# Clearing the two hop accumulation tables in seven paced pieces instead of one transfer each

A Trainium2 kernel in raw Bass, reviewed for correctness before it was run.

## The reference

~~~python
import numpy as np
import jax
import jax.numpy as jnp
def _softmax(x, axis=-1):
    return jax.nn.softmax(x, axis=axis)
def _gelu(x):
    return jax.nn.gelu(x, approximate=True)
def _silu(x):
    return jax.nn.silu(x)
def _sigmoid(x):
    return jax.nn.sigmoid(x)
def _layernorm(x, axis=-1, eps=1e-05):
    m = jnp.mean(x, axis=axis, keepdims=True)
    v = jnp.var(x, axis=axis, keepdims=True)
    return (x - m) / jnp.sqrt(v + eps)
def _scatter_add(tgt, idx, src, axis=0):
    return tgt.at[idx].add(src)
def _segment_sum(src, seg, n):
    return jax.ops.segment_sum(src, seg, n)
kernel_name = 'mk_gnn_preln_d4_gnn_r64_25ff53'
def setup_inputs(seed: int=0):
    np.random.seed(seed)
    _w = jnp.asarray
    def _rec_inputs():
        import jax
        import jax.numpy as jnp
        _gk = jax.random.key(seed)
        x = -0.000202 + 1 * jax.random.normal(jax.random.fold_in(_gk, 1), (100000, 64), jnp.float32)
        src = jax.random.randint(jax.random.fold_in(_gk, 2), (50000,), 0, 100000, jnp.int32)
        dst = jax.random.randint(jax.random.fold_in(_gk, 3), (50000,), 0, 100000, jnp.int32)
        _o = jnp.argsort(dst, stable=True)
        src = src[_o]
        dst = dst[_o]
        edge_attr_32 = 0.000216709 + 1.00012 * jax.random.normal(jax.random.fold_in(_gk, 12), (50000, 32), jnp.float32)
        edge_weight = jax.random.uniform(jax.random.fold_in(_gk, 14), (50000,), jnp.float32, 0.0, 1)
        return (x, src, dst, edge_attr_32, edge_weight)
    x, src, dst, edge_attr_32, edge_weight = _rec_inputs()
    def _L0_gnn_setup():
        import jax, jax.numpy as jnp
        import numpy as np
        N_NODES = 100000
        def _spmm(edge_index, edge_weight, x):
            dst, src = (edge_index[0], edge_index[1])
            msgs = edge_weight[:, None] * x[src]
            return jax.ops.segment_sum(msgs, dst, num_segments=N_NODES)
        key = jax.random.key(seed)
        k1, k2, k3, k4 = jax.random.split(key, 4)
        N, E, D = (N_NODES, 50000, 64)
        features = jax.random.normal(k1, (N, D), dtype=jnp.float32)
        edge_weight = jax.random.uniform(k2, (E,), dtype=jnp.float32)
        dst = jax.random.randint(k3, (E,), 0, N)
        src = jax.random.randint(k4, (E,), 0, N)
        edge_index = jnp.stack([dst, src]).astype(jnp.int64)
        return {'features': features, 'edge_weight': edge_weight, 'edge_index': edge_index, 'degree': 2}
    _L0_gnn_all = _L0_gnn_setup()
    _L0_gnn_in = {k: v for k, v in _L0_gnn_all.items() if k in ()}
    del _L0_gnn_all
    def _L1_gnn_setup():
        import jax, jax.numpy as jnp
        import numpy as np
        N = 100000
        M = 25000
        IN_C = 64
        OUT_C = 64
        key = jax.random.key(seed)
        k1, k2, k3 = jax.random.split(key, 3)
        x = jax.random.normal(k1, (N, IN_C), dtype=jnp.float32)
        edge_index = jax.random.randint(k2, (2, M), 0, N, dtype=jnp.int64)
        limit = np.sqrt(6.0 / (IN_C + OUT_C))
        W = jax.random.uniform(k3, (IN_C, OUT_C), dtype=jnp.float32, minval=-limit, maxval=limit)
        b = jnp.zeros((OUT_C,), dtype=jnp.float32)
        return {'x': x, 'edge_index': edge_index, 'W': W, 'b': b}
    _L1_gnn_all = _L1_gnn_setup()
    _L1_gnn_in = {k: v for k, v in _L1_gnn_all.items() if k in ('W', 'b')}
    del _L1_gnn_all
    def _L2_gnn_setup():
        import jax, jax.numpy as jnp
        import numpy as np
        N_NODES = 100000
        N_EDGES = 25000
        DIM = 64
        key = jax.random.key(seed)
        k1, k2, k3, k4 = jax.random.split(key, 4)
        x = jax.random.normal(k1, (N_NODES, DIM), dtype=jnp.float32)
        edge_index = jax.random.randint(k2, (2, N_EDGES), 0, N_NODES, dtype=jnp.int64)
        W1 = jax.random.normal(k3, (DIM, DIM), dtype=jnp.float32) * 0.05
        b1 = jnp.zeros((DIM,), dtype=jnp.float32)
        W2 = jax.random.normal(k4, (DIM, DIM), dtype=jnp.float32) * 0.05
        b2 = jnp.zeros((DIM,), dtype=jnp.float32)
        return {'x': x, 'edge_index': edge_index, 'W1': W1, 'b1': b1, 'W2': W2, 'b2': b2}
    _L2_gnn_all = _L2_gnn_setup()
    _L2_gnn_in = {k: v for k, v in _L2_gnn_all.items() if k in ('W1', 'b1', 'W2', 'b2')}
    del _L2_gnn_all
    def _L3_gnn_setup():
        import jax, jax.numpy as jnp
        import numpy as np
        N_NODES = 50000
        N_EDGES = 12500
        D_NODE = 64
        D_EDGE = 32
        D_HID = 128
        def _mlp(x, W1, b1, W2, b2):
            return jax.nn.relu(x @ W1 + b1) @ W2 + b2
        key = jax.random.key(seed)
        ks = jax.random.split(key, 12)
        inp = {'nodes': jax.random.normal(ks[0], (N_NODES, D_NODE), dtype=jnp.float32), 'row': jax.random.randint(ks[1], (N_EDGES,), 0, N_NODES, dtype=jnp.int32), 'col': jax.random.randint(ks[2], (N_EDGES,), 0, N_NODES, dtype=jnp.int32), 'edge_features': jax.random.normal(ks[3], (N_EDGES, D_EDGE), dtype=jnp.float32)}
        d_in_msg = 2 * D_NODE + D_EDGE
        inp['mW1'] = jax.random.normal(ks[4], (d_in_msg, D_HID), dtype=jnp.float32) / np.sqrt(d_in_msg)
        inp['mb1'] = jnp.zeros((D_HID,), dtype=jnp.float32)
        inp['mW2'] = jax.random.normal(ks[5], (D_HID, D_NODE), dtype=jnp.float32) / np.sqrt(D_HID)
        inp['mb2'] = jnp.zeros((D_NODE,), dtype=jnp.float32)
        d_in_upd = 2 * D_NODE
        inp['uW1'] = jax.random.normal(ks[6], (d_in_upd, D_HID), dtype=jnp.float32) / np.sqrt(d_in_upd)
        inp['ub1'] = jnp.zeros((D_HID,), dtype=jnp.float32)
        inp['uW2'] = jax.random.normal(ks[7], (D_HID, D_NODE), dtype=jnp.float32) / np.sqrt(D_HID)
        inp['ub2'] = jnp.zeros((D_NODE,), dtype=jnp.float32)
        return inp
    _L3_gnn_all = _L3_gnn_setup()
    _L3_gnn_in = {k: v for k, v in _L3_gnn_all.items() if k in ('mW1', 'mb1', 'mW2', 'mb2', 'uW1', 'ub1', 'uW2', 'ub2')}
    del _L3_gnn_all
    return {'x': x, 'src': src, 'dst': dst, 'edge_attr_32': edge_attr_32, 'edge_weight': edge_weight, 'L1_gnn_W': _L1_gnn_in['W'], 'L1_gnn_b': _L1_gnn_in['b'], 'L2_gnn_W1': _L2_gnn_in['W1'], 'L2_gnn_b1': _L2_gnn_in['b1'], 'L2_gnn_W2': _L2_gnn_in['W2'], 'L2_gnn_b2': _L2_gnn_in['b2'], 'L3_gnn_mW1': _L3_gnn_in['mW1'], 'L3_gnn_mb1': _L3_gnn_in['mb1'], 'L3_gnn_mW2': _L3_gnn_in['mW2'], 'L3_gnn_mb2': _L3_gnn_in['mb2'], 'L3_gnn_uW1': _L3_gnn_in['uW1'], 'L3_gnn_ub1': _L3_gnn_in['ub1'], 'L3_gnn_uW2': _L3_gnn_in['uW2'], 'L3_gnn_ub2': _L3_gnn_in['ub2']}
def reference(x, src, dst, edge_attr_32, edge_weight, L1_gnn_W, L1_gnn_b, L2_gnn_W1, L2_gnn_b1, L2_gnn_W2, L2_gnn_b2, L3_gnn_mW1, L3_gnn_mb1, L3_gnn_mW2, L3_gnn_mb2, L3_gnn_uW1, L3_gnn_ub1, L3_gnn_uW2, L3_gnn_ub2):
    import jax
    import jax.numpy as jnp
    def _L0_gnn_ref(features, edge_weight, edge_index, degree):
        import jax, jax.numpy as jnp
        import numpy as np
        N_NODES = 100000
        def _spmm(edge_index, edge_weight, x):
            dst, src = (edge_index[0], edge_index[1])
            msgs = edge_weight[:, None] * x[src]
            return jax.ops.segment_sum(msgs, dst, num_segments=N_NODES)
        x = features
        for _ in range(degree):
            x = _spmm(edge_index, edge_weight, x)
        return x
    def _L1_gnn_ref(x, edge_index, W, b):
        import jax, jax.numpy as jnp
        import numpy as np
        N = 100000
        M = 25000
        IN_C = 64
        OUT_C = 64
        h = x @ W
        n = x.shape[0]
        row, col = (edge_index[0], edge_index[1])
        loop = jnp.arange(n, dtype=edge_index.dtype)
        row = jnp.concatenate([row, loop])
        col = jnp.concatenate([col, loop])
        w = jnp.ones(row.shape[0], dtype=h.dtype)
        deg = jax.ops.segment_sum(w, col, num_segments=n)
        deg_inv_sqrt = deg ** (-0.5)
        deg_inv_sqrt = jnp.where(jnp.isinf(deg_inv_sqrt), 0.0, deg_inv_sqrt)
        norm = deg_inv_sqrt[row] * w * deg_inv_sqrt[col]
        msgs = norm[:, None] * h[row]
        out = jax.ops.segment_sum(msgs, col, num_segments=n)
        return out + b
    def _L2_gnn_ref(x, edge_index, W1, b1, W2, b2):
        import jax, jax.numpy as jnp
        import numpy as np
        N_NODES = 100000
        N_EDGES = 25000
        DIM = 64
        src = edge_index[0]
        dst = edge_index[1]
        agg = jax.ops.segment_sum(x[src], dst, num_segments=x.shape[0])
        h = x + agg
        h = jax.nn.relu(h @ W1.T + b1)
        out = h @ W2.T + b2
        return out
    def _L3_gnn_ref(nodes, row, col, edge_features, mW1, mb1, mW2, mb2, uW1, ub1, uW2, ub2):
        import jax, jax.numpy as jnp
        import numpy as np
        N_NODES = 50000
        N_EDGES = 12500
        D_NODE = 64
        D_EDGE = 32
        D_HID = 128
        def _mlp(x, W1, b1, W2, b2):
            return jax.nn.relu(x @ W1 + b1) @ W2 + b2
        msg_in = jnp.concatenate([nodes[row], nodes[col], edge_features], axis=-1)
        messages = _mlp(msg_in, mW1, mb1, mW2, mb2)
        aggregated = jax.ops.segment_sum(messages, col, num_segments=nodes.shape[0])
        upd_in = jnp.concatenate([nodes, aggregated], axis=-1)
        return _mlp(upd_in, uW1, ub1, uW2, ub2)
    edge_index = jnp.stack([src, dst])
    h = jnp.maximum(_layernorm(x, axis=-1), 0.0)
    x = x + _L0_gnn_ref(h, edge_weight, edge_index, 2)
    h = jnp.maximum(_layernorm(x, axis=-1), 0.0)
    x = x + _L1_gnn_ref(h, edge_index, L1_gnn_W, L1_gnn_b)
    h = jnp.maximum(_layernorm(x, axis=-1), 0.0)
    x = x + _L2_gnn_ref(h, edge_index, L2_gnn_W1, L2_gnn_b1, L2_gnn_W2, L2_gnn_b2)
    h = jnp.maximum(_layernorm(x, axis=-1), 0.0)
    x = x + _L3_gnn_ref(h, src, dst, edge_attr_32, L3_gnn_mW1, L3_gnn_mb1, L3_gnn_mW2, L3_gnn_mb2, L3_gnn_uW1, L3_gnn_ub1, L3_gnn_uW2, L3_gnn_ub2)
    return x
_drawn_inputs = setup_inputs
def setup_inputs(seed=0):
    import zlib
    import numpy as np
    out = dict(_drawn_inputs(seed))
    spreads = {'L1_gnn_b': (0.0, 0.1),
     'L2_gnn_b1': (0.0, 0.37),
     'L2_gnn_b2': (0.0, 0.1),
     'L3_gnn_mb1': (0.0, 0.361),
     'L3_gnn_mb2': (0.0, 0.1),
     'L3_gnn_ub1': (0.0, 0.1),
     'L3_gnn_ub2': (0.0, 0.1)}
    factors = {}
    for name, (base, spread) in spreads.items():
        noise = np.random.default_rng([zlib.crc32(name.encode()), seed]).standard_normal(out[name].shape)
        drawn = base * np.exp(spread * noise) if base else spread * noise
        out[name] = jnp.asarray(drawn.astype(out[name].dtype))
    for name, factor in factors.items():
        out[name] = (out[name] * factor).astype(out[name].dtype)
    return out
~~~

## The kernel before

This version passed the check below.

Parts that the change does not touch are left out, as marked.

~~~python
from contextlib import ExitStack
import concourse.bass as bass
from concourse import mybir
P = 128
N = 100000
E = 50000
D = 64
DE = 32
DH = 128
EC = -(-E // P)
T = EC + 1
ELAST = E - (P - 1) * EC
G = 14
U = T // G
STEPS = U // 2
NU = -(-N // (P * G))
DSTEPS = NU // 2
BETWEEN = 2
W = G * D
HB = G // 2
C = D + 1
ROWS = P * T
PIECES = 25
KEYS = 3 + EC
SC = 1000
SG = 17
SCALE = 1.0 / (1 << 16)
BIG = float(1 << 20)
SPLIT = 16
EDGE_LOADS = 17
ATTR_ROWS = 400
EPS = 1e-5
assert G == 14 and T % (2 * G) == 0 and NU % 4 == 0 and W % P == 0
assert EC % SG == 0 and E % SC == 0 and E < 1 << 16 and E % ATTR_ROWS == 0
F32 = mybir.dt.float32
I32 = mybir.dt.int32
BF16 = mybir.dt.bfloat16
ALU = mybir.AluOpType
ACT = mybir.ActivationFunctionType
X = mybir.AxisListType.X
class Signal:
    def __init__(self, sem, keys, early=(), n=0):
        self.sem, self.keys, self.n, self.raised = sem, list(keys), n, 0
        self.early = sorted((k for k in keys if k[0] in early), key=lambda k: early.index(k[0]))
        self.late = [k for k in keys if k not in self.early]
    def at(self, i, key):
        if key in self.early:
            if isinstance(i, int) and i == 0:
                return self.sem, self.early.index(key) + 1
            i = i - 1
        at = self.keys.index(key) + 1
        if self.early and isinstance(i, int) and i == self.n - 1:
            at = self.late.index(key) + 1
        return self.sem, i * len(self.keys) + (len(self.early) + at)
    def check(self, key):
        order = [*self.early, *self.keys * (self.n - 1), *self.late] if self.early else self.keys
        assert order[self.raised % len(order)] == key, (key, order, self.raised)
        self.raised += 1
    def raise_by(self, instruction, key):
        self.check(key)
        instruction.then_inc(self.sem, 1)
    def raise_now(self, engine, key):
        self.check(key)
        engine.sem_inc(self.sem, 1)
class Ticks:
    def __init__(self, sem, keys, late=()):
        self.sem, self.keys, self.late, self.raised = sem, list(keys), set(late), 0
    def at(self, j, key):
        return self.sem, (j + (key in self.late)) * len(self.keys) + self.keys.index(key) + 1
    def check(self, key):
        assert self.keys[self.raised % len(self.keys)] == key, (key, self.keys, self.raised)
        self.raised += 1
    def raise_by(self, instruction, key):
        self.check(key)
        instruction.then_inc(self.sem, 1)
    def skip(self, engine, key, number):
        self.check(key)
        ahead = number * len(self.keys) + self.keys.index(key)
        if ahead:
            engine.wait_ge(self.sem, ahead)
        engine.sem_inc(self.sem, 1)
class Settled:
    def __init__(self, engine, passed):
        self.engine, self.passed = engine, passed
    def wait_ge(self, sem, value):
        self.engine.wait_ge(sem, value)
        if not isinstance(value, int):
            self.engine.sem_inc(self.passed, 1)
class Own:
    def __init__(self, engine, sem):
        self.engine, self.sem, self.before, self.per, self.k, self.i = engine, sem, 0, 0, 0, 0
    def start(self):
        self.before, self.k = self.k, 0
    def step(self, i):
# ... lines 95 to 111 left out
def gnn(nc, x, src, dst, edge_attr, edge_weight, W1g, b1g, W2a, b2a, W2b, b2b, mW1, mb1, mW2, mb2, uW1, ub1,
        uW2, ub2, out):
    ctx = ExitStack()
    with ctx:
        def sb(name, shape, dt=F32):
            return ctx.enter_context(nc.sbuf_tensor(name, shape, dt))
        def sem(name):
            return ctx.enter_context(nc.semaphore(name))
        def dram(name, shape):
            return nc.dram_tensor(name, shape, F32, kind="Internal").ap()
        tables = [dram(f"table{k}", [ROWS + P, D]) for k in range(2)]
        hop = [dram(f"hop_{n}", [ROWS + 4 * P, D]) for n in ("even", "odd")]
        xu = dram("xu", [ROWS + N + 4 * P, D])
        x1 = xu[ROWS:ROWS + N, :]
# ... lines 126 to 128 left out
        dst_s, src_s = (nc.dram_tensor(n, [E, 1], I32, kind="Internal").ap() for n in ("dst_sorted", "src_sorted"))
        weight_s, attr_s = dram("weight_sorted", [E, 1]), dram("attr_sorted", [E, DE])
        ms1, hs2 = dram("ms1", [P, T * D]), dram("hs2", [P, T * D])
        def rows(t):
            return t[0:ROWS, :].rearrange("(p c) d -> p (c d)", p=P)
        zeros = sb("zeros", [P, G * DE])
        ident = sb("ident", [P, P])
        upper = sb("upper", [P, P])
# ... lines 137 to 252 left out
        tp = [ctx.enter_context(nc.psum_tensor(f"tp{b}", [P, 1024], F32)) for b in range(2)]
        mm = [ctx.enter_context(nc.psum_tensor(f"mm{b}", [P, 1024], F32)) for b in range(2)]
# ... lines 255 to 260 left out
        def cols(ap, c, n=G):
            return ap[:, bass.ds(c, n)].unsqueeze(2).broadcast_to([P, n, D])
        def halves(t):
            return t.rearrange("p (s g) d -> p s g d", s=2)
# ... lines 265 to 272 left out
        def stat(q, k):
            return st[q][:, k, :].unsqueeze(2).broadcast_to([P, G, D])
        s_passed = sem("waits_passed")
        s_const = sem("constants_ready")
# ... lines 277 to 312 left out
        s_pick = sem("pick_ready")
        s_hop_init = [sem(f"hop_{n}_cleared") for n in ("even", "odd")]
        s_x1_init = sem("x1_started")
        HALF = [range(0, 8), range(8, G)]
        s_own = sem("dve_prep_own")
        s_fixpart = sem("first_node_sums_ready")
        WEIGHTS = 12 + 4 + 4 * 3 + 4
# ... lines 320 to 355 left out
        LANES = range(2)
        class Dense:
# ... lines 358 to 372 left out
            copied = Ticks(sem("dense_copied"), [("h2", 0), ("y3", 1), ("h3", 1), ("h3", 0), ("y3", 0), ("h1", 1), ("h1", 0), ("h2", 1)],
                            [("h2", 0), ("y3", 1), ("h3", 1), ("h3", 0), ("y3", 0)])
            product = Ticks(sem("dense_product"), [("h2", 1), ("h2", 0), ("even", 1), ("odd", 1), ("even", 0), ("odd", 0), ("h1", 1), ("h1", 0)],
                            [("h2", 1), ("h2", 0), ("even", 1), ("odd", 1), ("even", 0), ("odd", 0)])
            hidden = Ticks(sem("dense_hidden"), [("h2", 1), ("h2", 0), ("even", 1), ("odd", 1), ("even", 0), ("odd", 0)],
                            [("h2", 1), ("h2", 0), ("even", 1), ("odd", 1), ("even", 0), ("odd", 0)])
            second = Ticks(sem("dense_second"), [("h2", 1), ("h2", 0), ("h3", 1), ("h3", 0)],
                            [("h2", 1), ("h2", 0), ("h3", 1), ("h3", 0)])
# ... lines 381 to 385 left out
        for k in range(2):
# ... lines 387 to 396 left out
            f.keys = [sem(f"hop{k}_keys_loaded{b}") for b in B2K] if k == 1 else None
            f.added = [sem(f"hop{k}_added_{n}") for n in ("even", "odd")]
            hops.append(f)
        sp_ = []
# ... lines 401 to 411 left out
        T_EARLY = ("vd", "ef", "ud", "us", "d1", "d2", "d3", "s3", "h3", "x", "g")
        T_TURNED = per_unit("m0", "m1", "vd", "ef", "us", "ud", "u0", "u1")
        T_MLP = per_unit("m0", "m1", "us", "ud", "u0", "u1")
# ... lines 415 to 437 left out
            idle_pass[0] = 0
            one_pass(None, None, False, 0, None)
            one_pass(0, 0, True, 1, 0)
            for i in range(1, STEPS):
                one_pass(0, i, False, i + 1, i)
            for n in range(BETWEEN):
                one_pass(None, None, False, STEPS + 1 + n, STEPS + n, between if n == 0 else None)
            one_pass(1, 0, True, S1_AT, S1_AT - 1)
            for i in range(1, S1_LOOP - last_apart):
                one_pass(1, i, False, i + S1_AT, i + (S1_AT - 1))
            for i in range(S1_LOOP - last_apart, STEPS):
                j, l = S1_AT + i, S1_AT + i - 1
                idle_pass[0] = j
                one_pass(1, i, False, j if j < DSTEPS else None, l if l < DSTEPS else None)
        block = ctx.enter_context(nc.Block())
        def drow(i, b):
            if isinstance(i, int):
                return min((2 * i + b) * P * G, N - P * G)
            return (2 * i + b) * (P * G)
        def ecol(i, b):
            return (2 * i + b) * G
        def tcol(i, b):
            return (U - 1 - b) * G - 2 * G * i
        def pair_sums(b, g):
            bank = (HB * b + g // 2) % 4
            at = bank % 2 * 512 + g % 2 * D
            return tp[bank // 2][:, at:at + D]
        def added_back(k, i, b):
            return [(s, 32 * (HB * i + (0 if b else n))) for s, n in zip(hops[k].added, (-3, -4))]
        def tunit(i, b):
            return U - 1 - b - 2 * i
        @block.sync
        def _(sp):
            after = Settled(sp, s_passed)
            n = (P - 1) * EC
            def load_edges(dst, src, edge_weight, loaded):
                def rows_of(t, s, p0, p1, at):
                    sp.dma_start(t[p0:p1, 0:EC], s[at:at + (p1 - p0) * EC].rearrange("(p c) -> p c", c=EC)).then_inc(loaded, 16)
                def row_part(t, s, p, c, at, w):
                    sp.dma_start(t[p:p + 1, c:c + w], s[at:at + w].rearrange("(p c) -> p c", p=1)).then_inc(loaded, 16)
                for t, s in ((dst_i, dst), (src_i, src), (wt, edge_weight)):
                    rows_of(t, s, 0, P - SPLIT, 0)
                    rows_of(t, s, P - SPLIT, P - 1, (P - SPLIT) * EC)
                    row_part(t, s, P - 1, 0, n, ELAST)
                rows_of(nxt_i, dst, 0, P - SPLIT, 1)
                rows_of(nxt_i, dst, P - SPLIT, P - 1, (P - SPLIT) * EC + 1)
                row_part(nxt_i, dst, P - 1, 0, n + 1, ELAST - 1)
                row_part(prv_i, dst, 0, 1, 0, EC - 1)
                rows_of(prv_i, dst, 1, P - SPLIT + 1, EC - 1)
                rows_of(prv_i, dst, P - SPLIT + 1, P - 1, (P - SPLIT + 1) * EC - 1)
                row_part(prv_i, dst, P - 1, 0, n - 1, ELAST)
                with nc.allow_non_contiguous_dma(reason="126 single keys"):
                    sp.dma_start(kn_i[0:P - 2, :], dst[EC:n].rearrange("(p c) -> p c", c=EC)[:, EC - 1:EC]).then_inc(loaded, 16)
            after.wait_ge(s_pad, 8)
            load_edges(dst, src, edge_weight, s_edges)
            after.wait_ge(s_const, 1)
            lo, hi = slice(0, D), slice(D, P)
            for o, s in ((wg[lo, 0:D], W1g), (wg[hi, C:C + D], W1g), (w2a[lo, 0:D], W2a), (w2a[hi, D:P], W2a),
                         (w2b[lo, 0:D], W2b), (w2b[hi, C:C + D], W2b), (m1[:, :], mW1[0:P, :]), (m2[:, :], mW2),
                         (u1[:, :], uW1), (u1s[lo, 0, :], uW1[0:D, :]), (u1s[hi, 1, :], uW1[0:D, :]),
                         (u2[:, :], uW2)):
                sp.dma_start(o, s).then_inc(s_weights, 16)
            for j in range(4):
                sp.dma_start(m1e[DE * j:DE * j + DE, j, :], mW1[P:P + DE, :]).then_inc(s_weights, 16)
            for j, v in enumerate((b1g, b2b, mb2, ub2)):
                for p in range(3):
                    c = C if j in (BG, B2) else D
                    sp.dma_start(bias_f[p:p + 1, j, 0:HB * c].rearrange("p (r d) -> p r d", d=c)[:, :, 0:D],
                                 v.rearrange("(p r d) -> p r d", p=1, r=1).broadcast_to([1, HB, D])).then_inc(s_weights, 16)
            with nc.allow_non_contiguous_dma(reason="bias columns"):
                for o, v in ((bcol[lo, 0:1], b2a), (bcol[hi, 0:1], b2a), (bcol[:, 1:2], mb1), (bcol[:, 2:3], ub1)):
                    sp.dma_start(o, v.rearrange("(d p) -> d p", p=1)).then_inc(s_weights, 16)
            w = G * DE
            for t, s in zip(hop, s_hop_init):
                cleared = t[0:ROWS, :].rearrange("(p c) d -> p (c d)", p=P).rearrange("p (k w) -> p k w", w=w)
                sp.dma_start(cleared, zeros[:, 0:w].unsqueeze(1).broadcast_to([P, T * D // w, w])).then_inc(s, 16)
            for t, end, s in ((hop[0], ROWS, s_hop_init[0]), (hop[1], ROWS, s_hop_init[1]), (xu, ROWS + N, s_x1_init)):
                sp.dma_start(t[end:end + 4 * P, :].rearrange("(p a) d -> p (a d)", p=P), zeros[:, 0:4 * D]).then_inc(s, 16)
            for t in tables:
                sp.dma_start(t[ROWS:ROWS + P, :], zeros[:, 0:D]).then_inc(s_cleared, 16)
            def long_rows(t):
                return t.rearrange("(a b) d -> a (b d)", a=ATTR_ROWS)
            after.wait_ge(s_order, 1)
            unsorted = sp.value_load(unsorted_i[0:1, 0:1])
            with sp.If(unsorted > 0):
                with sp.Fori(0, E // SC) as j:
                    after.wait_ge(s_chunk_free, j + 1)
                    sp.dma_start(chunk_i, dst.rearrange("(a n) -> a n", a=1)[:, bass.ds(j * SC, SC)]
                                 .broadcast_to([P, SC])).then_inc(s_chunk, 16)
                after.wait_ge(s_sorted, 4 * 16 * EC)
                sp.sem_inc(s_attr, 16)
                load_edges(*(t.rearrange("a b -> (a b)") for t in (dst_s, src_s, weight_s)), s_reloaded)
            def key_load(u, b):
                sp.dma_start(key_row_of[b], key_rows[bass.ds(u, 1), :, :].rearrange("u g m -> u (g m)")
                             .broadcast_to([P, G * P])).then_inc(hops[1].keys[b], 16)
            sp.wait_ge(s_krow, 4)
            sp.dma_start(key_rows.rearrange("u g m -> g u m"), krow.rearrange("g (u m) -> g u m", m=P)).then_inc(s_krow, 16)
            for u in range(U):
                i, b = u // 2, u % 2
                sp.wait_ge(hops[0].got[u % 4], 16 * G * (u // 4 + 1))
                if i:
                    sp.wait_ge(s_kept[b], 16 * i)
                sp.dma_start(rows(xu)[:, ecol(i, b) * D:ecol(i, b) * D + W], flat(ga_of[u % 4])).then_inc(s_kept[b], 16)
                if u == 4:
                    with sp.If(unsorted < 1):
                        sp.dma_start(long_rows(attr_s), long_rows(edge_attr)).then_inc(s_attr, 16)
                if u < PIECES:
                    at = slice(u * N // PIECES, (u + 1) * N // PIECES)
                    sp.dma_start(x1[at, :], x[at, :]).then_inc(s_x1_init, 16)
            sp.wait_ge(s_krow, 4 + 16)
            sp.wait_ge(*hops[0].picked.at(STEPS - 1, ("k", 1, 1)))
            for b in B2K:
                key_load(tunit(0, b), b)
            def hop_load(i, b):
                for o, t in ((hin[b], hop[0]), (ga[b], hop[1])):
                    sp.dma_start(flat(o), rows(t)[:, bass.ds(tcol(i, b) * D, W)]).then_inc(hops[1].load[b], 16)
            def hop_loads(i):
                for b in B2K:
                    after.wait_ge(*hops[1].in_free.at(i, ("x", b)))
                    hop_load(i + 1, b)
                    after.wait_ge(*hops[1].compared.at(i, ("k", b, 1)))
                    key_load(tunit(i + 1, b), b)
            for s in hops[0].added:
                sp.wait_ge(s, 32 * HB * STEPS)
            for b in B2K:
                sp.wait_ge(s_kept[b], 16 * STEPS)
                hop_load(0, b)
            hop_loads(0)
            with sp.Fori(1, STEPS - 1) as i:
                hop_loads(i)
            def node_rows(t, i, q):
                return t[bass.ds(drow(i, q), P * G), :].rearrange("(p g) d -> p g d", g=G)
            def dense_load(j, q):
                sp.dma_start(full(lane_x[q]), node_rows(x1, j, q)).then_inc(dn_load[q], 16)
            def dense_next(j, q):
                if j is not None and not (isinstance(j, int) and j == DSTEPS - 1):
                    after.wait_ge(*dn.taken.at(j, ("x2", q)))
                    dense_load(j + 1, q)
            def dense_store(l, q):
                if l is not None:
                    after.wait_ge(*dn.taken.at(l, ("out", q)))
                    if isinstance(l, int) and l == DSTEPS - 1 and q == 0:
                        after.wait_ge(s_dense[1], 16 * DSTEPS)
                    sp.dma_start(node_rows(out, l, q), full(lane_o[q])).then_inc(s_dense[q], 16)
            def source_load(i, b):
                for t, s in ((xin, xs1), (hin, ms1)):
                    sp.dma_start(flat(t[b]), s[:, bass.ds(ecol(i, b) * D, W)]).then_inc(sp_[1].load[b], 16)
            def source_state(k, i, b):
                f, at = sp_[k], bass.ds(ecol(i, b) * D, W)
                after.wait_ge(*f.state_ready.at(i, ("x", b)))
                state, rest = ((source_c[0], xs1), (h, ms1)) if k == 0 else ((source_c[1], xs2), (h, hs2))
# ... lines 589 to 594 left out
            def tail(i, b, c):
# ... lines 596 to 602 left out
                else:
                    sp.dma_start(ef[b][P - 1:P, :, :],
                                 zeros[P - 1:P, 0:G * DE].rearrange("p (c d) -> p c d", d=DE)).then_inc(tt.load[b], 16)
            def edge_rows(i, b):
                n = (P - 1) * EC
# ... lines 608 to 699 left out
        def _(pool):
            after = Settled(pool, s_passed)
            nc.gpsimd.memset(zeros[:, :], 0.0).then_inc(s_pad, 1)
            for t, v in ((dst_i, N), (nxt_i, N), (prv_i, -1), (src_i, 0), (kn_i, N)):
                nc.gpsimd.memset(t[:, :], v).then_inc(s_pad, 1)
            nc.gpsimd.memset(wt[:, :], 0.0).then_inc(s_pad, 1)
            nc.gpsimd.memset(ef[0][:, :, :], 0.0).then_inc(s_pad, 1)
            nc.gpsimd.memset(ones[:, :], 1.0).then_inc(s_rowno, 1)
            nc.gpsimd.iota(rowno[:, :], pattern=[[1, T]], base=0, channel_multiplier=T,
                           allow_small_or_imprecise_dtypes=True).then_inc(s_rowno, 1)
            after.wait_ge(s_rowno, 1)
            nc.gpsimd.affine_select(out=ident[:, :], in_=ones[:, :], pattern=[[-1, P]], base=0, channel_multiplier=1,
                                    compare_op=ALU.is_equal, fill=0.0).then_inc(s_rowno, 1)
            nc.gpsimd.affine_select(out=upper[:, :], in_=ones[:, :], pattern=[[1, P]], base=0, channel_multiplier=-1,
                                    compare_op=ALU.is_gt, fill=0.0).then_inc(s_rowno, 1)
            nc.gpsimd.affine_select(out=rows3[:, :], in_=ones[:, :], pattern=[[0, P]], base=3, channel_multiplier=-1,
                                    compare_op=ALU.is_gt, fill=0.0).then_inc(s_rowno, 1)
            nc.gpsimd.affine_select(out=diag[:, 1, :], in_=ones[:, :], pattern=[[1, P]], base=-1, channel_multiplier=-1,
                                    compare_op=ALU.is_equal, fill=0.0).then_inc(s_rowno, 1)
            for j in range(2):
                nc.gpsimd.affine_select(out=lower[:, j, 0:P], in_=ones[:, :], pattern=[[-1, P]], base=j * P,
                                        channel_multiplier=1, compare_op=ALU.is_gt, fill=0.0).then_inc(s_rowno, 1)
                nc.gpsimd.affine_select(out=lower[:, j, P:2 * P], in_=ones[:, :], pattern=[[-1, P]], base=(j - 1) * P,
                                        channel_multiplier=1, compare_op=ALU.is_gt, fill=0.0).then_inc(s_rowno, 1)
            nc.gpsimd.iota(spare[:, :], pattern=[[0, T // 4], [P, 4]], base=N, channel_multiplier=1,
                           allow_small_or_imprecise_dtypes=True).then_inc(s_rowno, 1)
            nc.gpsimd.memset(pick[:, :, :], 1.0).then_inc(s_pick, 1)
            after.wait_ge(s_pick, 1)
            nc.gpsimd.affine_select(out=pick[:, :, :], in_=pick[:, :, :], pattern=[[-1, G], [0, P]], base=0,
                                    channel_multiplier=1, compare_op=ALU.is_equal, fill=0.0).then_inc(s_pick, 1)
            nodes_max = pool.to_reg(N - 1)
            rows_max = pool.to_reg(ROWS + P - 1)
            after.wait_ge(s_order, 1)
            with pool.If(pool.value_load(unsorted_i[0:1, 0:1]) > 0):
                nc.gpsimd.iota(gap, pattern=[[-1, SC + EC - 1]], base=EC - 1, channel_multiplier=EC,
                               allow_small_or_imprecise_dtypes=True).then_inc(s_sort_slot, 1)
                nc.gpsimd.iota(number, pattern=[[1, T]], base=0, channel_multiplier=EC,
                               allow_small_or_imprecise_dtypes=True).then_inc(s_sort_slot, 1)
                nc.gpsimd.memset(attr_slot, 0.0).then_inc(s_sort_slot, 1)
                after.wait_ge(s_sort_slot, 3)
                after.wait_ge(s_rank, 1)
                edges_max = pool.to_reg(E - 1)
                with pool.Fori(0, EC // SG) as i:
                    for o, t in ((rank_slot, kidx), (number_slot, map_idx), (dst_slot, dst_i), (src_slot, src_i),
                                 (weight_slot, wt)):
                        nc.gpsimd.tensor_copy(o[:, :], t[:, bass.ds(i * SG, SG)]).then_inc(s_sort_slot, 1)
                    after.wait_ge(s_sort_slot, 3 + 5 * i + 5)
                    for g in range(SG):
                        nc.gpsimd.indirect_dma_start(
                            attr_slot[:, g, :], None, edge_attr, bass.IndirectOffsetOnAxis(number_slot[:, g:g + 1], 0),
                            bounds_check=edges_max, oob_is_err=False).then_inc(s_attr_got, 16)
                    after.wait_ge(s_attr_got, 16 * SG * i + 16 * SG)
                    for o, t in ((dst_s, dst_slot), (src_s, src_slot), (weight_s, weight_slot), (attr_s, attr_slot)):
                        for g in range(SG):
                            nc.gpsimd.indirect_dma_start(
                                o, bass.IndirectOffsetOnAxis(rank_slot[:, g:g + 1], 0),
                                t[:, g, :] if t is attr_slot else t[:, g:g + 1], None,
                                bounds_check=edges_max, oob_is_err=False).then_inc(s_sorted, 16)
                    after.wait_ge(s_sorted, 4 * 16 * SG * i + 4 * 16 * SG)
            def slot_copy(o, i_):
                return nc.gpsimd.tensor_copy(o, i_).then_inc(s_slot, 1)
            def gather(o, table, idx, s, columns=range(G)):
                for g in columns:
                    nc.gpsimd.indirect_dma_start(
                        o[:, g, :], None, table, bass.IndirectOffsetOnAxis(idx[:, g:g + 1], 0)).then_inc(s, 16)
            after.wait_ge(s_node, 1)
            base = 0
            hop_max, all_max = pool.to_reg(ROWS + 4 * P - 1), pool.to_reg(ROWS + N + 4 * P - 1)
            f = hops[0]
            for u in range(4):
                slot_copy(isl_of[u][:, :], dstc_i[:, u * G:u * G + G])
                after.wait_ge(s_slot, base + u + 1)
                gather(ga_of[u], x, isl_of[u], f.got[u])
            base += 4
            def hop0(i):
                for b in B2K:
                    u = 2 * i + b
                    after.wait_ge(*f.sums.at(i, ("m", b)))
                    after.wait_ge(s_index, u + 1)
                    for q in range(HB):
                        odd = (HB * b + q) % 2
                        if u == 0 and q < 2:
                            after.wait_ge(s_hop_init[odd], 32)
                        else:
                            after.wait_ge(f.added[odd], 32 * (HB * i + (HB * b + q) // 2))
                        for g in (2 * q, 2 * q + 1):
                            nc.gpsimd.indirect_dma_start(
                                hop[odd], bass.IndirectOffsetOnAxis(osl[b][:, g:g + 1], 0), acc[b][:, g, :], None,
                                compute_op=ALU.add).then_inc(f.added[odd], 16)
                        if u + 4 < U:
                            if q == 0:
                                after.wait_ge(s_kept[b], 16 * (i + 1))
                            gather(ga_of[u % 4], x, isl_of[u % 4], f.got[u % 4], (2 * q, 2 * q + 1))
            for i in range(STEPS):
                hop0(i)
            for s in f.added:
                after.wait_ge(s, 32 * HB * STEPS)
            def fix_border(table, index, limit, n):
                nc.gpsimd.indirect_dma_start(hsum[:, :], None, table, bass.IndirectOffsetOnAxis(index[:, EC:T], 0),
                                             bounds_check=limit, oob_is_err=False).then_inc(s_head, 16)
                after.wait_ge(s_head, 16 * n)
                pool.dma_start(rows(table)[:, EC * D:T * D], hsum[:, :]).then_inc(s_ends, 16)
                after.wait_ge(s_ends, 16)
            after.wait_ge(s_ptr, 1)
            for t, o in ((hop[0], hsum[:, :]), (hop[1], fix[:, 0:D])):
                nc.gpsimd.indirect_dma_start(o, None, t, bass.IndirectOffsetOnAxis(ptr_i[:, EC:T], 0),
                                             bounds_check=hop_max, oob_is_err=False).then_inc(s_head, 16)
            after.wait_ge(s_head, 32)
            for b in B2K:
                after.wait_ge(s_kept[b], 16 * STEPS)
            after.wait_ge(s_x1_init, (PIECES + 1) * 16)
            def hop1(i, first):
                f = hops[1]
                for b in B2K:
                    after.wait_ge(*f.slot.at(i, ("i", b)))
                    for q in range(HB):
                        after.wait_ge(*f.sums.at(i, ("m", b, q)))
                        if not (first and b == 0 and q < 2):
                            after.wait_ge(f.added[(HB * b + q) % 2], 32 * (HB * i + (HB * b + q) // 2))
                        for g in (2 * q, 2 * q + 1):
                            nc.gpsimd.indirect_dma_start(
                                xu, bass.IndirectOffsetOnAxis(osl[b][:, g:g + 1], 0), acc[b][:, g, :], None,
                                compute_op=ALU.add).then_inc(f.added[(HB * b + q) % 2], 16)
            steps(pool, STEPS, hop1)
            for s in hops[1].added:
                after.wait_ge(s, 32 * HB * STEPS)
            fix_border(xu, u_i, all_max, 3)
            after.wait_ge(s_cleared, 2 * 16)
            for k, f in enumerate(sp_):
                if k == 0:
                    table, index = xu, u_i
                else:
                    table, index = tables[k - 1], ptr_i
                    for b in B2K:
                        after.wait_ge(sp_[0].kept[b], 2 * 16 * STEPS)
                def body(i, first):
                    for n, b in enumerate(B2K if k == 0 else B2K[::-1]):
                        if not first:
                            if k == 0:
                                after.wait_ge(*f.centred.at(i - 1, ("l", b)))
                            else:
                                after.wait_ge(*f.ga_free.at(i - 1, ("g", b)))
                        slot_copy(isl[b][:, :], index[:, bass.ds(ecol(i, b), G)])
                        after.wait_ge(s_slot, base + 2 * i + n + 1)
                        gather(ga[b], table, isl[b], f.got[b])
                for i in range(STEPS):
                    body(i, i == 0)
                base += 2 * STEPS
                for b in B2K:
                    after.wait_ge(f.stored[b], 16 * STEPS)
                nc.gpsimd.indirect_dma_start(hsum[:, :], None, tables[k], bass.IndirectOffsetOnAxis(head_i[:, :], 0),
                                             bounds_check=rows_max, oob_is_err=False).then_inc(s_head, 16)
                after.wait_ge(s_fix, k + 1)
                nc.gpsimd.indirect_dma_start(tables[k], bass.IndirectOffsetOnAxis(head_i[:, :], 0), fix[:, 0:D], None,
                                             bounds_check=rows_max, oob_is_err=False).then_inc(s_fixed, 16)
                pool.dma_start(rows(tables[k])[:, EC * D:T * D], fix[:, D:2 * D]).then_inc(s_fixed, 16)
                after.wait_ge(s_fixed, 32 * (k + 1))
            def t_gather(i, first=False):
# ... lines 858 to 894 left out
        def _(pe):
# ... lines 896 to 1056 left out
            def dense_wide(j, n, q):
                if j is None:
                    dn.product.skip(pe, (n, q), idle_pass[0])
                    return
                if n == "odd":
                    pe.wait_ge(*dn.hidden.at(j, ("even", q)))
                else:
                    pe.wait_ge(*dn.copied.at(j, ("h2" if n == "h2" else "h3", q)))
                weights = w2a[:, :] if n == "h2" else u1s[:, int(n == "odd"), :]
                product(mm[q], weights, lane_v[q], q, None, dn.product, (n, q))
            def dense_back(j, n, q):
# ... lines 1068 to 1073 left out
                else:
                    pe.wait_ge(*dn.hidden.at(j, ("odd", q)))
                    by_row(mm[q], [flat(lane_z[q]), flat(lane_v[q])], u2[:, :], BU, dn.second, (n, q))
            def source_turn(i, b, first):
# ... lines 1078 to 1090 left out
            def one_pass(k, i, first, j, l, between=None):
# ... lines 1092 to 1104 left out
                if k == 1:
                    source_product(i, 1)
                dense_wide(l, "odd", 1)
                if between is not None:
                    sums_span(between)
# ... lines 1110 to 1112 left out
                dense_turn(j, "h1", 1)
                dense_wide(l, "odd", 0)
                dense_first(j, 1)
                dense_back(l, "h3", 0)
# ... lines 1117 to 1235 left out
        def _(act):
# ... lines 1237 to 1326 left out
            def dense_relu(j, n, q):
# ... lines 1328 to 1330 left out
                act.wait_ge(*dn.product.at(j, (n, q)))
                o, k = (lane_v if n == "odd" else lane_z)[q], 0 if n == "h2" else 2
                dn.hidden.raise_by(nc.scalar.activation(flat(o), mm[q][:, 0:W], ACT.Relu, bias=bcol[:, k:k + 1]), (n, q))
            def dense_mean_back(j, q):
# ... lines 1335 to 1349 left out
            def one_pass(k, i, first, j, l, between=None):
# ... lines 1351 to 1370 left out
                dense_std(j, "l1", 1)
                dense_relu(l, "odd", 1)
                if k is not None:
                    ln_squares(sp_[k], i, [1], "l", source_c[k], "v" if k else None)
# ... lines 1375 to 1381 left out
                dense_copy(j, "h1", 1)
                dense_relu(l, "odd", 0)
                dense_square(j, "l2", 1)
                dense_std(j, "l2", 1)
# ... lines 1386 to 1484 left out
        def _(dve):
            V = nc.vector
# ... lines 1487 to 1668 left out
            def centre_weights():
                dve.wait_ge(s_weights, WEIGHTS * 16)
                for t, n in ((wg[:, :], 2), (w2b[:, :], 2), (bias_f[:, BG, 0:HB * C], HB), (bias_f[:, B2, 0:HB * C], HB)):
# ... lines 1672 to 1674 left out
                    link(V.tensor_scalar(by_node[:, :, D], by_node[:, :, D], 1.0 / D, None, ALU.mult))
                    link(V.scalar_tensor_tensor(own_part, mean.broadcast_to([P, n, D]), -1.0, own_part, ALU.mult, ALU.add))
                for p in range(3):
                    link(V.tensor_copy(bias_part, bias_f))
# ... lines 1679 to 1852 left out
            def dense_centre(own, j, q):
# ... lines 1854 to 1856 left out
                own.wait(marks["l1", q])
                mean = norm_t["l1"][q][:, 0, :].unsqueeze(2).broadcast_to([P, G, D])
                dn.centred.raise_by(V.scalar_tensor_tensor(lane_x[q], mean, -1.0 / D, lane_x[q], ALU.mult, ALU.add), ("l1", q))
            def dense_spread(j, n, q):
# ... lines 1861 to 1870 left out
            def dense_normal(own, j, n, q):
# ... lines 1872 to 1876 left out
                if n == "l1" and not (isinstance(j, int) and j == 0):
                    dve.wait_ge(*dn.turned.at(j - 1, ("h3", q)))
                by = norm_t[n][q][:, 3, :].unsqueeze(2).broadcast_to([P, G, D])
                dn.rows.raise_by(V.scalar_tensor_tensor(lane_h[q], norm_x[n][q], 0.0, by, ALU.max, ALU.mult), key)
            def dense_add(j, n, q):
# ... lines 1882 to 2327 left out
_INS = ["x", "src", "dst", "edge_attr_32", "edge_weight", "L1_gnn_W", "L1_gnn_b", "L2_gnn_W1", "L2_gnn_b1",
        "L2_gnn_W2", "L2_gnn_b2", "L3_gnn_mW1", "L3_gnn_mb1", "L3_gnn_mW2", "L3_gnn_mb2", "L3_gnn_uW1",
        "L3_gnn_ub1", "L3_gnn_uW2", "L3_gnn_ub2"]
def kernel(**inputs):
# ... lines 2332 to 2336 left out
    for name in _INS:
# ... lines 2338 to 2340 left out
        args.append(nc.dram_tensor(f"in_{name}", a.shape, mybir.dt.from_np(a.dtype), kind="ExternalInput").ap())
    args.append(nc.dram_tensor("out_x", (N, D), F32, kind="ExternalOutput").ap())
# ... lines 2343 to 2346 left out
~~~

## The change

Each hop table was zeroed by one large DMA on the sync queue. The change cuts that clear into `CLEARS = 7` equal pieces per table and lets the sync engine issue a new piece only as earlier ones complete. About two pieces are then outstanding at a time, and other DMA traffic can interleave with the clears. The pool engine's first accumulation into each table now waits for the new total of seven pieces plus the tail rows.

~~~diff
--- before.py
+++ after.py
@@ -15,8 +15,9 @@
 STEPS = U // 2
 NU = -(-N // (P * G))
 DSTEPS = NU // 2
 BETWEEN = 2
+CLEARS = 7
 W = G * D
 HB = G // 2
 C = D + 1
 ROWS = P * T
@@ -509,9 +510,14 @@
                     sp.dma_start(o, v.rearrange("(d p) -> d p", p=1)).then_inc(s_weights, 16)
             w = G * DE
             for t, s in zip(hop, s_hop_init):
                 cleared = t[0:ROWS, :].rearrange("(p c) d -> p (c d)", p=P).rearrange("p (k w) -> p k w", w=w)
-                sp.dma_start(cleared, zeros[:, 0:w].unsqueeze(1).broadcast_to([P, T * D // w, w])).then_inc(s, 16)
+                k = T * D // w // CLEARS
+                for piece in range(CLEARS):
+                    if piece > 1:
+                        sp.wait_ge(s, 16 * (piece - 1))
+                    sp.dma_start(cleared[:, piece * k:piece * k + k, :],
+                                 zeros[:, 0:w].unsqueeze(1).broadcast_to([P, k, w])).then_inc(s, 16)
             for t, end, s in ((hop[0], ROWS, s_hop_init[0]), (hop[1], ROWS, s_hop_init[1]), (xu, ROWS + N, s_x1_init)):
                 sp.dma_start(t[end:end + 4 * P, :].rearrange("(p a) d -> p (a d)", p=P), zeros[:, 0:4 * D]).then_inc(s, 16)
             for t in tables:
                 sp.dma_start(t[ROWS:ROWS + P, :], zeros[:, 0:D]).then_inc(s_cleared, 16)
@@ -778,9 +784,9 @@
                     after.wait_ge(s_index, u + 1)
                     for q in range(HB):
                         odd = (HB * b + q) % 2
                         if u == 0 and q < 2:
-                            after.wait_ge(s_hop_init[odd], 32)
+                            after.wait_ge(s_hop_init[odd], 16 * (CLEARS + 1))
                         else:
                             after.wait_ge(f.added[odd], 32 * (HB * i + (HB * b + q) // 2))
                         for g in (2 * q, 2 * q + 1):
                             nc.gpsimd.indirect_dma_start(
~~~

## The check

The check is the build for the chip, then a run in the instruction-level simulator with its race detector on. The run must end, and the outputs must be finite and agree with the reference within bounds. The ways it can end:

A. it passes
B. a data race: two accesses to the same memory (SBUF, PSUM or DRAM) that nothing orders, a PSUM bank conflict among them
C. a semaphore race: a wait that different increments can meet, or an increment or clear that is not ordered with a wait and can change what the wait sees
D. deadlock or hang: instructions wait on each other for ever, whether the build finds the cycle, the simulator stops, or the run times out
E. NaN or inf turns up in an output or on the way
F. wrong values: finite, but they differ from the reference by more than the check allows
G. a read of memory that was never written or still holds another tile's data, or an access out of bounds
H. the build refuses the kernel: no space, an operand or instruction that the hardware rules do not allow, or a check of the builder such as low-precision accumulation
I. the chip stops the program with an error

## The review, before the run

**Shapes and coverage.** EC = 391, T = 392, D = 64 and w = 14·32 = 448, so T·D // w = 25088 // 448 = 56. With `CLEARS = 7`, k = 8, and 7·8 = 56 leaves no remainder. `cleared[:, piece*k:piece*k + k, :]` is [128, 8, 448] and the broadcast of `zeros` is also [128, 8, 448]. Every row of `hop[n][0:ROWS]` is written once and the pieces are disjoint. Safe.

**Source data.** `zeros` is written by the pool's first memset. The sync engine passed `after.wait_ge(s_pad, 8)` earlier, and eight memsets raise `s_pad`. Safe.

**Final count.** Each `s_hop_init[n]` receives 7·16 from the pieces and 16 from the 4·P tail rows, so 128. The pool waits for `16 * (CLEARS + 1)` = 128, which needs every increment. For u = 0, q = 0 gives `odd` = 0 and q = 1 gives `odd` = 1, so each table is waited on once before its first accumulate. Later accumulates on the pool follow those waits, and hop loads follow `f.added`. The table data is fully ordered.

**Progress.** At piece 2 the wait is 16 with 32 already issued. At piece 6 it is 80 with 96 issued. The sync engine never waits for an increment it has yet to issue, and the edge and weight loads come earlier in its stream. No deadlock.

**Names.** `k` becomes a local of the sync function. The visible nested function that uses the name, `source_state(k, i, b)`, has it as a parameter. Safe in the lines shown.

**The intermediate waits.** This is the place to trust least:

`if piece > 1: sp.wait_ge(s, 16 * (piece - 1))`

Pieces 0 and 1 are issued with nothing between them, and both carry `.then_inc(s, 16)` on the same semaphore. Before piece 2 the sync engine waits for 16. Piece 0 alone can supply that 16, piece 1 alone can supply it, or part of each can. At piece 3 the wait is 32 with pieces 0, 1 and 2 issued (48), so again any two could meet it. The same holds up to piece 6, where 80 is awaited with 96 issued. Every intermediate wait leaves one DMA's worth of increments unaccounted for, so none of them identifies which piece has landed.

Sharing the sync queue does not rescue this. The Trainium skill's "DMA: Bandwidth & Descriptors" says completion is not FIFO per issuing engine. It also says two DMAs in flight on one semaphore can satisfy a wait meant for the first, and it advises one semaphore per in-flight slot.

The rest of the kernel is written to avoid this pattern. In the hop-0 store loop, `if i: sp.wait_ge(s_kept[b], 16 * i)` stands before every later store on `s_kept[b]`. The other ordering, through `got` and the pool's `s_kept` wait of four units earlier, guarantees only 16·(i − 1). The explicit wait is what keeps a single store outstanding, and those stores go to disjoint rows on this same queue. The `f.added` waits likewise require both outstanding DMAs before the next pair. `Ticks.skip` waits for all earlier ticks before its own `sem_inc`.

No data depends on which clear finished, so values would be right in any order and no memory race follows. A detector that requires each wait to be met by a determined set of increments should still reject the first such wait, on `hop_even_cleared` at 16, early in the run. The change would survive if the detector took DMAs of one queue as completing in order, but the `s_kept` code argues against that.

**Other classes.** Numerics are unchanged, no PSUM is touched, and all indices are in bounds. Operand forms match the old clear apart from the count of 8 instead of 56.

A 0.15, B 0.02, C 0.78, D 0.01, E 0.005, F 0.01, G 0.01, H 0.01, I 0.005

Forecast: C

## The result

The version failed with a semaphore race.

~~~text
SemaphoreRace: SP (I-106) waits for semaphore $141 hop_even_cleared >= 16, which can be met by SP (I-103) (incremented it to 16) and also by SP (I-104) (incremented it to 32): on hardware the wait may pass after either.
~~~

## The repair

A later version passed the same check. Against the failing version:

~~~diff
--- before.py
+++ after.py
@@ -503,26 +503,26 @@
             for j, v in enumerate((b1g, b2b, mb2, ub2)):
                 for p in range(3):
                     c = C if j in (BG, B2) else D
                     sp.dma_start(bias_f[p:p + 1, j, 0:HB * c].rearrange("p (r d) -> p r d", d=c)[:, :, 0:D],
                                  v.rearrange("(p r d) -> p r d", p=1, r=1).broadcast_to([1, HB, D])).then_inc(s_weights, 16)
             with nc.allow_non_contiguous_dma(reason="bias columns"):
                 for o, v in ((bcol[lo, 0:1], b2a), (bcol[hi, 0:1], b2a), (bcol[:, 1:2], mb1), (bcol[:, 2:3], ub1)):
                     sp.dma_start(o, v.rearrange("(d p) -> d p", p=1)).then_inc(s_weights, 16)
             w = G * DE
-            for t, s in zip(hop, s_hop_init):
-                cleared = t[0:ROWS, :].rearrange("(p c) d -> p (c d)", p=P).rearrange("p (k w) -> p k w", w=w)
-                k = T * D // w // CLEARS
-                for piece in range(CLEARS):
-                    if piece > 1:
-                        sp.wait_ge(s, 16 * (piece - 1))
-                    sp.dma_start(cleared[:, piece * k:piece * k + k, :],
-                                 zeros[:, 0:w].unsqueeze(1).broadcast_to([P, k, w])).then_inc(s, 16)
+            wide_rows = T * D // w // CLEARS
+            for piece in range(CLEARS):
+                for t, s in zip(hop, s_hop_init):
+                    cleared = t[0:ROWS, :].rearrange("(p c) d -> p (c d)", p=P).rearrange("p (k w) -> p k w", w=w)
+                    if piece:
+                        sp.wait_ge(s, 16 * piece)
+                    sp.dma_start(cleared[:, piece * wide_rows:piece * wide_rows + wide_rows, :],
+                                 zeros[:, 0:w].unsqueeze(1).broadcast_to([P, wide_rows, w])).then_inc(s, 16)
             for t, end, s in ((hop[0], ROWS, s_hop_init[0]), (hop[1], ROWS, s_hop_init[1]), (xu, ROWS + N, s_x1_init)):
                 sp.dma_start(t[end:end + 4 * P, :].rearrange("(p a) d -> p (a d)", p=P), zeros[:, 0:4 * D]).then_inc(s, 16)
             for t in tables:
                 sp.dma_start(t[ROWS:ROWS + P, :], zeros[:, 0:D]).then_inc(s_cleared, 16)
             def long_rows(t):
                 return t.rearrange("(a b) d -> a (b d)", a=ATTR_ROWS)
             after.wait_ge(s_order, 1)
             unsorted = sp.value_load(unsorted_i[0:1, 0:1])
             with sp.If(unsorted > 0):
~~~

## Why

The fault lies in how the sync engine paces the clears of one table on one semaphore:

`if piece > 1:`
`sp.wait_ge(s, 16 * (piece - 1))`

The pieces of a table all carry `.then_inc(s, 16)` on the same `s`. For `hop[0]`, pieces 0 and 1 are issued with no wait between them, so increments worth 32 are on their way. Before piece 2 the sync engine waits for 16·(2 − 1) = 16.

This is the only wait for 16 on `hop_even_cleared` in the clear loop. Only pieces 0 and 1 raise that semaphore before it, because the tail rows of the table are cleared later in the sync stream. The message's I-103 and I-104 are therefore these two pieces, and I-106 is the wait before piece 2. The message says that the wait "can be met by SP (I-103) (incremented it to 16) and also by SP (I-104) (incremented it to 32)". In this run the two increments reached 16 and then 32. Nothing fixes that order, so a passed wait does not say which piece has landed.

Both DMAs were issued from SP, and the tool still treats their completions as unordered. The same arithmetic holds for the later pieces: 16·(piece − 1) is awaited with 16·piece issued, up to 80 awaited with 96 issued at piece 6, and likewise for the odd table. The tool stopped at the first wait, so the run does not show the others being rejected.

The repair changes two things that matter, together. The piece loop becomes the outer loop and the tables the inner one, and the wait becomes:

`if piece:`
`sp.wait_ge(s, 16 * piece)`

When it is reached, exactly `piece` clears have been issued on that semaphore, so the value awaited equals everything issued. Before piece 1 it is 16 of 16, and before piece 6 it is 96 of 96. Every increment is needed, so the wait has only one meaning. This is a cure and does not merely silence the check: when a piece is issued, every earlier piece on its semaphore has completed.

The wait's new value is what removes the race. The loop interchange keeps the overlap, because the even and odd tables each have a semaphore and one piece of each can be in flight. Keeping the old loop order with `16 * piece` should also remove the race, with one piece at a time within a table; that is not run.

The tail clear still goes out while piece 6 may be in flight on the same semaphore. No wait on that semaphore stands between them. The next waiter in the lines shown is the pool's `after.wait_ge(s_hop_init[odd], 16 * (CLEARS + 1))`, which needs 128 of 128.

Renaming `k` to `wide_rows` and computing it once have nothing to do with the fault. The repair's diff leaves the pool's wait as it was.

The evidence does not settle which instruction I-105 is. It also does not show whether pacing the clears gains any time.

## On a chip

Wrong data is not to be expected on a chip: the pieces write disjoint rows, and the pool accumulates only after all 128 increments of a table, so the early waits guard nothing but the pace. The pace itself could be looser than intended, since the Trainium skill's "DMA: Bandwidth & Descriptors" says that increments of two DMAs in flight on one semaphore can together fill a count meant for the first. This rests on that page and on the code; no chip run is shown.

## The review in hindsight

The forecast was right, and the message names the wait that the review picked: `hop_even_cleared` at 16. The deciding step was to set the value awaited beside the total already issued, 16 against 32 at piece 2, and to ask which DMA could supply it.

The review then argued against the obvious way out, that one sync queue might complete its DMAs in order. It did so from the documentation on completion order and from the `s_kept` loop, where `if i: sp.wait_ge(s_kept[b], 16 * i)` keeps a single store outstanding per semaphore. The repair puts the clears into that same form.

It also kept two questions apart: the table data is ordered by the full wait for 128, yet an intermediate wait can still be ambiguous. That separation kept it from reading safe data as a pass.

One thing was not worked out. The description of about two pieces outstanding does not hold where the loop moves from the even table to the odd one. Two even pieces can still be in flight there when two odd ones are issued without a wait, which makes four. This does not bear on the race.

## What to carry to other kernels

When one DMA is split into several on one semaphore, write down for every wait the value awaited and the total issued so far. If the total is larger, ask whether an earlier wait already fixes which DMAs have completed. Where nothing does, different DMAs can meet the wait. The check rejected such a wait here, although both DMAs came from one queue and a later wait for the full count protects the data. To keep two transfers in flight, give each its own semaphore and wait for everything issued on it, as the repair does with the even and odd tables.
